# Moving the FFN residual accumulation of the first three batches from VectorE to ScalarE and GpSimd through a new SBUF staging tile

A Trainium2 kernel in raw Bass, reviewed for correctness before it was run.

## The reference

~~~python
import numpy as np
import jax
import jax.numpy as jnp
def _softmax(x, axis=-1):
    return jax.nn.softmax(x, axis=axis)
def _gelu(x):
    return jax.nn.gelu(x, approximate=True)
def _silu(x):
    return jax.nn.silu(x)
def _sigmoid(x):
    return jax.nn.sigmoid(x)
def _layernorm(x, axis=-1, eps=1e-05):
    m = jnp.mean(x, axis=axis, keepdims=True)
    v = jnp.var(x, axis=axis, keepdims=True)
    return (x - m) / jnp.sqrt(v + eps)
def _scatter_add(tgt, idx, src, axis=0):
    return tgt.at[idx].add(src)
def _segment_sum(src, seg, n):
    return jax.ops.segment_sum(src, seg, n)
kernel_name = 'mk_adaln_d1_jaxref_r4_51b11c'
def setup_inputs(seed: int=0):
    np.random.seed(seed)
    _w = jnp.asarray
    def _L0_attn_setup():
        import jax, jax.numpy as jnp
        import numpy as np
        EMBED_DIM = 256
        NUM_HEADS = 16
        HEAD_DIM = EMBED_DIM // NUM_HEADS
        key = jax.random.key(seed)
        k1, k2, k3, k4 = jax.random.split(key, 4)
        B, S, D = (2, 512, EMBED_DIM)
        x = jax.random.normal(k1, (B, S, D), dtype=jnp.float32)
        xpos = jax.random.randint(k2, (B, S), 0, 512, dtype=jnp.int32)
        qkv_w = jax.random.normal(k3, (3 * D, D), dtype=jnp.float32) * D ** (-0.5)
        proj_w = jax.random.normal(k4, (D, D), dtype=jnp.float32) * D ** (-0.5)
        proj_b = jnp.zeros((D,), dtype=jnp.float32)
        return {'x': x, 'xpos': xpos, 'qkv_w': qkv_w, 'proj_w': proj_w, 'proj_b': proj_b}
    _L0_attn_in = _L0_attn_setup()
    def _L0_ffn_setup():
        import jax, jax.numpy as jnp
        import numpy as np
        B, T, D, H, R, N = (16, 256, 256, 64, 64, 8)
        key = jax.random.key(seed)
        ks = jax.random.split(key, 8)
        s = lambda k, shape, fan: jax.random.normal(k, shape, jnp.float32) / np.sqrt(fan)
        return {'x': jax.random.normal(ks[0], (B, T, D), jnp.float32), 'W_base': s(ks[1], (D, D), D), 'b_base': jnp.zeros((D,), jnp.float32), 'W_enc': s(ks[2], (N, D, H), D), 'b_enc': jnp.zeros((N, H), jnp.float32), 'W_dec': s(ks[3], (N, H, D), H), 'b_dec': jnp.zeros((N, D), jnp.float32), 'W_down': s(ks[4], (N, D, R), D), 'b_down': jnp.zeros((N, R), jnp.float32), 'W_up': s(ks[5], (N, R, D), R), 'b_up': jnp.zeros((N, D), jnp.float32), 'connected_idx': jnp.arange(N, dtype=jnp.int32)}
    _L0_ffn_in = _L0_ffn_setup()
    _L0_c = _w((lambda *s: np.random.randn(*s).astype(np.float32) * 0.05)(4, 256))
    _L0_wmod = _w((lambda *s: np.random.randn(*s).astype(np.float32) * 0.05)(256, 6 * 256) * 256 ** (-0.5))
    _d = {'L0_attn_x': _L0_attn_in['x'], 'L0_attn_xpos': _L0_attn_in['xpos'], 'L0_attn_qkv_w': _L0_attn_in['qkv_w'], 'L0_attn_proj_w': _L0_attn_in['proj_w'], 'L0_attn_proj_b': _L0_attn_in['proj_b'], 'L0_ffn_W_base': _L0_ffn_in['W_base'], 'L0_ffn_b_base': _L0_ffn_in['b_base'], 'L0_ffn_W_enc': _L0_ffn_in['W_enc'], 'L0_ffn_b_enc': _L0_ffn_in['b_enc'], 'L0_ffn_W_dec': _L0_ffn_in['W_dec'], 'L0_ffn_b_dec': _L0_ffn_in['b_dec'], 'L0_ffn_W_down': _L0_ffn_in['W_down'], 'L0_ffn_b_down': _L0_ffn_in['b_down'], 'L0_ffn_W_up': _L0_ffn_in['W_up'], 'L0_ffn_b_up': _L0_ffn_in['b_up'], 'L0_ffn_connected_idx': _L0_ffn_in['connected_idx'], 'L0_c': _L0_c, 'L0_wmod': _L0_wmod}
    _x0 = _d['L0_attn_x']
    _d['L0_attn_x'] = jax.random.normal(jax.random.fold_in(jax.random.key(seed), 1), (4, 1024, 256), dtype=_x0.dtype)
    del _x0
    return _d
def reference(L0_attn_x, L0_attn_xpos, L0_attn_qkv_w, L0_attn_proj_w, L0_attn_proj_b, L0_ffn_W_base, L0_ffn_b_base, L0_ffn_W_enc, L0_ffn_b_enc, L0_ffn_W_dec, L0_ffn_b_dec, L0_ffn_W_down, L0_ffn_b_down, L0_ffn_W_up, L0_ffn_b_up, L0_ffn_connected_idx, L0_c, L0_wmod):
    def _L0_attn_ref(x, xpos, qkv_w, proj_w, proj_b):
        import jax, jax.numpy as jnp
        import numpy as np
        EMBED_DIM = 256
        NUM_HEADS = 16
        HEAD_DIM = EMBED_DIM // NUM_HEADS
        B, S, D = x.shape
        H, hd = (NUM_HEADS, D // NUM_HEADS)
        scale = hd ** (-0.5)
        qkv = x @ qkv_w.T
        qkv = qkv.reshape(B, S, 3, H, hd)
        qkv = jnp.transpose(qkv, (0, 3, 2, 1, 4))
        q, k, v = (qkv[:, :, 0], qkv[:, :, 1], qkv[:, :, 2])
        scores = jnp.einsum('bhqd,bhkd->bhqk', q, k) * scale
        probs = jax.nn.softmax(scores, axis=-1)
        out = jnp.einsum('bhqk,bhkd->bhqd', probs, v)
        out = jnp.transpose(out, (0, 2, 1, 3)).reshape(B, S, D)
        out = out @ proj_w.T + proj_b
        return out
    def _L0_ffn_ref(x, W_base, b_base, W_enc, b_enc, W_dec, b_dec, W_down, b_down, W_up, b_up, connected_idx):
        import jax, jax.numpy as jnp
        import numpy as np
        B, T, D, H, R, N = (16, 256, 256, 64, 64, 8)
        base = jnp.einsum('btd,de->bte', x, W_base) + b_base
        h = jax.nn.relu(jnp.einsum('btd,ndh->nbth', x, W_enc) + b_enc[:, None, None, :])
        recon = jnp.einsum('nbth,nhd->nbtd', h, W_dec) + b_dec[:, None, None, :]
        losses = jnp.mean((recon - x[None]) ** 2, axis=(2, 3))
        top1 = jnp.argmin(losses, axis=0)
        adp = connected_idx[top1]
        Wd, bd = (W_down[adp], b_down[adp])
        Wu, bu = (W_up[adp], b_up[adp])
        mid = jax.nn.relu(jnp.einsum('btd,bdr->btr', x, Wd) + bd[:, None, :])
        adapter_out = jnp.einsum('btr,brd->btd', mid, Wu) + bu[:, None, :]
        return base + adapter_out
    x = L0_attn_x
    mod = (_silu(L0_c) @ L0_wmod).reshape(L0_c.shape[0], 6, 1, -1)
    sa, ca, ga, sb, cb, gb = (mod[:, 0], mod[:, 1], mod[:, 2], mod[:, 3], mod[:, 4], mod[:, 5])
    ga = (2 * (ga >= 0) - 1) * jnp.maximum(jnp.abs(ga), 0.25)
    gb = (2 * (gb >= 0) - 1) * jnp.maximum(jnp.abs(gb), 0.25)
    h = _layernorm(x, axis=-1) * (1 + ca) + sa
    x = x + ga * _L0_attn_ref(h, L0_attn_xpos, L0_attn_qkv_w, L0_attn_proj_w, L0_attn_proj_b)
    h = _layernorm(x, axis=-1) * (1 + cb) + sb
    x = x + gb * _L0_ffn_ref(h, L0_ffn_W_base, L0_ffn_b_base, L0_ffn_W_enc, L0_ffn_b_enc, L0_ffn_W_dec, L0_ffn_b_dec, L0_ffn_W_down, L0_ffn_b_down, L0_ffn_W_up, L0_ffn_b_up, L0_ffn_connected_idx)
    return x
_drawn_inputs = setup_inputs
def setup_inputs(seed=0):
    import zlib
    import numpy as np
    out = dict(_drawn_inputs(seed))
    spreads = {'L0_attn_proj_b': (0.0, 0.565),
     'L0_ffn_b_base': (0.0, 0.316),
     'L0_ffn_b_enc': (0.0, 0.1),
     'L0_ffn_b_dec': (0.0, 0.1),
     'L0_ffn_b_down': (0.0, 0.472),
     'L0_ffn_b_up': (0.0, 0.343)}
    factors = {'L0_attn_qkv_w': 2.818, 'L0_attn_proj_w': 2.766}
    for name, (base, spread) in spreads.items():
        noise = np.random.default_rng([zlib.crc32(name.encode()), seed]).standard_normal(out[name].shape)
        drawn = base * np.exp(spread * noise) if base else spread * noise
        out[name] = jnp.asarray(drawn.astype(out[name].dtype))
    for name, factor in factors.items():
        out[name] = (out[name] * factor).astype(out[name].dtype)
    return out
~~~

## The kernel before

This version passed the check below.

Parts that the change does not touch are left out, as marked.

~~~python
from collections import Counter, deque
from contextlib import ExitStack
import concourse.bass as bass
from concourse import mybir
F = mybir.dt.float32
R = mybir.dt.float32r
I32 = mybir.dt.int32
U32 = mybir.dt.uint32
ACT = mybir.ActivationFunctionType
ALU = mybir.AluOpType
AX = mybir.AxisListType
NB, T, D = 4, 1024, 256
NH, HD = 16, 16
NE, H = 8, 64
QC = 48
QM = QC + 2
UB = 64
NU = UB * NB
NM = 32 * 8 * NB
EPS = 1e-5
PIECES = {"qk": 2, "v": 2, "proj": 2, "enc": 2, "half": 2, "base": 2, "mid": 2,
          "out": 2}
BANKED = {"modmm", "modT", "modT2", "ln1turn", "qk", "v", "mturn", "oturn", "atturn", "proj", "xturn", "enc", "gsq",
          "half", "base", "select", "mid", "out", "setupa", "setupb", "setupq", "setupc"}
SHORT = {"ln1turn", "mturn", "oturn", "atturn", "xturn", "select", "modT2"}
QUIET = {"oput", "oget", "orec", "osum", "onorm", "wbload", "gates", "ln1load", "ln1s", "ln1n", "prep", "prepb", "xload", "addx", "bn2", "ln2s", "ln2n", "xsq", "xhi", "xsp", "ehi", "elo", "wsplit", "wload", "sbc", "scale", "pick", "fetch"}
BURST = 3
SHARE = (1.3, 1.8, 1.8, 2.4)
LIGHT = 66
LEAD = 50
SPLIT = 2
MB, EB, XB = (0, 1, 2), (3, 4, 5), 6
SEQ = [(gi, c) for gi in range(4 * NB - 3) for c in range(2)]
SEQ += [(4 * NB - 3 + g, c) for c in range(2) for g in range(3)]
LAST = NB - 1
PARTED = (LAST - 1, LAST)
def plan():
# ... lines 38 to 45 left out
    for b in range(NB + 1):
        B = UB * b
# ... lines 48 to 451 left out
def adaln_block(nc, x, wqkvT, wpT, pb, wbase, bbase, wenc, benc, bencc, wdec, wdecT, bdecT,
                wdown, bdown, wup, bup, cidx, cT, wmod, consts, out):
    ctx = ExitStack()
    with ctx:
        def sb(name, shape, dt=F):
            return ctx.enter_context(nc.sbuf_tensor(name, shape, dt))
        def sem(name):
            return ctx.enter_context(nc.semaphore(name))
        pM = ctx.enter_context(nc.psum_tensor("pM", [128, 3, 512], F))
        pE = ctx.enter_context(nc.psum_tensor("pE", [128, 3, 512], F))
        pO = ctx.enter_context(nc.psum_tensor("pO", [128, 512], F))
        pX = ctx.enter_context(nc.psum_tensor("pX", [128, 512], F))
        modd = nc.dram_tensor("modd", [NB, 6 * D], F, kind="Internal").ap()
        outs = nc.dram_tensor("outs", [2, 2, 128, 512], F, kind="Internal").ap()
        wsum = nc.dram_tensor("wsum", [8, 512], F, kind="Internal").ap()
        QO = sb("QO", [128, 3, 2, T], R)
        KO = sb("KO", [128, 3, 2, T], R)
        V = sb("V", [128, 2, 8, NH, HD + 1])
        P = sb("P", [128, 3, 4, 512])
        hi = sb("hi", [128, T], R)
        lo = sb("lo", [128, T], R)
        osb = sb("osb", [128, 512])
        AT = sb("AT", [128, 2, T])
        asum = sb("asum", [128, 512])
        orow = sb("orow", [128, 32])
        xin = sb("xin", [128, 2, D])
        h1T = sb("h1T", [128, 2, T])
        h2f = sb("h2f", [128, 2, 512])
        h2h = sb("h2h", [128, 2, T], R)
        h2l = sb("h2l", [128, 2, T], R)
        x2 = sb("x2", [128, 8, D])
        Xr = sb("Xr", [128, 4, D])
        Xs = sb("Xs", [128, 4, 2, D + 2], R)
        Hs = sb("Hs", [128, 4, 4, 2, 128], R)
        mid = sb("mid", [128, 512])
        wqkv_s = sb("wqkv_s", [128, 2, 3 * D])
        wpg = sb("wpg", [128, 2, D])
        wbh = sb("wbh", [128, 2, D], R)
# ... lines 490 to 559 left out
        S = Steps()
        nth, turn = S.nth, S.turn
        s_full = [sem(f"full{i}") for i in range(7)]
        s_free = [sem(f"free{i}") for i in range(7)]
        s_pv = sem("pv")
        s_sgexp, s_hi, s_qh, s_ql, s_osb, s_xsq = (sem(n) for n in ("sgexp", "hi", "qh", "ql", "osb", "xsq"))
        s_sg, s_modT, s_gates, s_zero = (sem(n) for n in ("sg", "modT", "gates", "zero"))
        s_mv1, s_xn0, s_mxc, s_mv2, s_XL = (sem(n) for n in ("mv1", "xn0", "mxc", "mv2", "XL"))
        s_be, s_bT, s_nbe, s_pl, s_pick, s_idx, s_vlink = (
            sem(n) for n in ("be", "bT", "nbe", "pl", "pick", "idx", "vlink"))
        s_rsum, s_at = sem("rsum"), sem("at")
        s_Hh, s_Hl, s_HL, s_Xh, s_Xl = (sem(n) for n in ("Hh", "Hl", "HLd", "Xh", "Xl"))
        s_fill, s_rs1, s_xn, s_mhl, s_rs2, s_X = (sem(n) for n in ("fill", "rs1", "xn", "mhl", "rs2", "X"))
        s_modT2, s_sbc, s_wd = (sem(n) for n in ("modT2", "sbc", "wd"))
        s_hh, s_hl, s_hL, s_wen, s_wdn, s_wdL = (
            sem(n) for n in ("hh", "hl", "hL", "wen", "wdn", "wdL"))
        s_wpg, s_wbg, s_x2, s_xone, s_wug, s_plink = (sem(n) for n in ("wpg", "wbg", "x2", "xone", "wug", "plink"))
        d_cst, d_cT, d_wmod0, d_wmod1, d_wqkv, d_kone, d_modd = (
            sem("d_" + n) for n in ("cst", "cT", "wmod0", "wmod1", "wqkv", "kone", "modd"))
        d_xin0 = [sem(f"d_xin{k}") for k in range(4)]
        d_xin, d_bc, d_sel, d_wd, d_wdn, d_wb, d_wp, d_outs = (
            sem("d_" + n) for n in ("xin", "bc", "sel", "wd", "wdn", "wb", "wp", "outs"))
        d_at, d_orow, d_sums, d_asum = (sem("d_" + n) for n in ("at", "orow", "sums", "asum"))
        d_x2 = [sem(f"d_x2{k}") for k in range(4)]
        d_out = [sem(f"d_out{k}") for k in range(4)]
        d_w = [sem(f"d_w{i}") for i in range(11)]
        d_op = [sem(f"d_op{g}") for g in range(4)]
        d_op0 = [[sem(f"d_opp{w}{half}") for half in range(2)] for w in range(2)]
        d_m = [[sem(f"d_m{i}{j}") for j in range(4)] for i in range(2)]
        def bank(s):
            i = turn[s][0]
            return pM[:, i, :] if i < 3 else pE[:, i - 3, :] if i < 6 else pX[:, :]
# ... lines 592 to 600 left out
        def fills(s):
            return s_full[turn[s][0]], 1
        def empties(s):
            return s_free[turn[s][0]], 1
        def landed(gi):
            return d_op[gi % 4], 16 * 12 * (gi // 4 + (gi % 4 > 0))
        def hidden_of(b, h):
            return nbe if (b, h) == (LAST, 1) else mid
        def operand(buf, gi, j, rows, sl):
            base = 64 * (j % 2)
            return buf[base:base + rows, gi % 3, j // 2, sl]
        def maximum(i):
# ... lines 613 to 616 left out
            return hq, 2 * jp + 1 - r % 2, r // 4, r // 2 % 2
        def move(gi, w, i, src, sl=slice(0, T)):
            par, r = divmod(i, 3)
            row, p0 = 64 * w + 32 * par, 64 * par + 16 * r
# ... lines 621 to 635 left out
            return hi, lo
        def split(b, k, c):
            return (s_hL, k - 1) if b == LAST and k > 1 else (s_hl, 4 * b + 2 * (k // 2) + c + 1)
        def hidden(b, t):
            return (s_HL, t - 3) if b == LAST and t > 3 else (s_Hl, nth["ehi", b, t])
        def thrice(mm, o, xh, xl, wh, wl, start, stop):
            mm(o, xh, wh, start, False)
            mm(o, xh, wl, False, False)
            return mm(o, xl, wh, False, stop)
        def alone(b, th):
            return (b, th) == (LAST, 0)
        def begun(s):
            return s[1] == LAST and s[2] > 1
        def step(s):
            return s if isinstance(s[0], tuple) else (s, 0)
        def tensor(e):
            pe = Waits(e)
            def mm(o, lhsT, rhs, start=True, stop=True):
                return e.matmul(o, lhsT, rhs, start=start, stop=stop)
            for s in S.list:
                s, piece = step(s)
                kind = s[0]
                if s in turn and piece == 0 and not (kind == "proj" and begun(s)):
                    pe.wait_ge(*vacant(s))
                    o = bank(s)
                elif s in turn:
                    o = bank(s)
                if kind == "E":
                    u, j = s[1:]
                    hq, kb = divmod(u, 8)
                    gi, c = SEQ[hq]
# ... lines 667 to 840 left out
                elif kind == "select":
                    b = s[1]
                    L = o[0:1, 0:8]
# ... lines 844 to 911 left out
        def scalar(e):
# ... lines 913 to 915 left out
            for s in S.list:
# ... lines 917 to 952 left out
                elif kind == "modmm":
                    j = s[1]
                    act.wait_ge(*full(*s))
                    e.activation(modr[:, 512 * j:512 * j + 512], bank(s)[0:NB, :], ACT.Copy).then_inc(*empties(s))
                elif kind == "ln1turn":
                    b, k = s[1:]
# ... lines 959 to 963 left out
                    for c in range(2):
                        a = e.activation(h1T[:, c, 256 * k:256 * k + 256], bank(s)[:, 256 * c:256 * c + 256],
                                         ACT.Identity, bias=modT[:, c, b:b + 1], scale=modT[:, 2 + c, b:b + 1])
                    a.then_inc(*empties(s))
                elif kind == "qk" and last:
                    b, g, half = s[1:]
# ... lines 970 to 980 left out
                    else:
                        e.activation(lo[:, cs].bitcast(F), bank(s), ACT.Identity, scale=qscale).then_inc(*empties(s))
                elif kind == "v" and last:
                    b, k = s[1:]
# ... lines 985 to 988 left out
                    e.activation(V[:, b % 2, 2 * k:2 * k + 2, :, 0:HD],
                                 bank(s).rearrange("p (t h e) -> p t h e", t=2, e=HD),
                                 ACT.Copy).then_inc(*empties(s))
                elif kind == "atturn":
                    act.wait_ge(*full("proj", LAST - 1, 3))
                    act.wait_ge(*full(*s))
                    e.activation(AT[64:128, 1, 512:1024], bank(s)[64:128, :], ACT.Copy).then_inc(*empties(s))
                elif kind == "xturn":
                    b, k = s[1:]
# ... lines 998 to 1007 left out
                    e.activation(h2f[:, c, :], bank(s), ACT.Identity, bias=modT2[:, c, b:b + 1],
                                 scale=modT2[:, 2 + c, b:b + 1],
                                 accum_out=xbar[:, c, th:th + 1]).then_inc(*empties(s))
                elif kind == "xhi" and s[1] < LAST:
                    b, k = s[1:]
                    c, th = k % 2, k // 2
                    act.wait_ge(*(full("out", b - 1, 3) if b else landed(1)))
                    act.wait_ge(*emptied("xturn", b, k))
                    e.activation(h2h[:, c, 512 * th:512 * th + 512], h2f[:, c, :], ACT.Copy).then_inc(s_hh, 1)
                elif kind == "xsp" and not alone(s[1], s[2] // 2):
                    b, k = s[1:]
# ... lines 1019 to 1024 left out
                    t0 = 2 * (k % 2)
                    e.activation(Xs[:, t0:t0 + 2, 0, 0:D], Xr[:, t0:t0 + 2, :], ACT.Copy).then_inc(s_Xh, 1)
                elif kind == "ehi" and not alone(s[1], s[2] // 4):
                    b, t = s[1:]
# ... lines 1029 to 1034 left out
                    e.activation(Hs[:, t % 4, :, 0, :], h2f[:, t % 2, :].rearrange("p (a n) -> p a n", a=4),
                                 ACT.Copy).then_inc(s_Hh, 1)
                elif kind == "xsq" and not alone(*s[1:]):
                    b, th = s[1:]
                    for c in range(2):
                        act.wait_ge(*emptied("xturn", b, 2 * th + c))
                        act.wait_ge(s_wbg, b + 1)
                        act.wait_ge(s_xsq, 4 * b + 2 * th + c)
                        e.activation(junkx[:, :], h2f[:, c, :], ACT.Square,
                                     accum_out=xsq[:, 2 * th + c:2 * th + c + 1]).then_inc(s_xsq, 1)
                elif kind == "mid" and last:
                    b, h = s[1:]
                    if (b, h) == (LAST, 1):
                        act.wait_ge(s_zero, 3)
                    elif (b, h) != (0, 0):
                        pb_, ph = (b, 0) if h else (b - 1, 1)
                        act.wait_ge(*full("out", pb_, 2 * ph + 1))
                    act.wait_ge(d_sel, 48 * (b + 1))
                    act.wait_ge(*full(*s))
                    e.activation(hidden_of(b, h)[0:H, :], bank(s)[0:H, :], ACT.Relu, bias=bdn[:, 0:1]).then_inc(*empties(s))
        def vector(e):
            dve = Waits(e)
            link = Link(s_vlink)
            def experts():
                dve.wait_ge(d_w[10], 16)
                e.tensor_copy(connf[:, :], conni[:, :]).then_inc(*link.up())
                dve.wait_ge(*link.now())
                e.tensor_scalar(sel[:, 4, :], connf[:, :], 0.0, 8.0, ALU.is_lt, ALU.mult).then_inc(*link.up())
                dve.wait_ge(*link.now())
                e.tensor_tensor(connf[:, :], connf[:, :], sel[:, 4, :], ALU.add).then_inc(*link.up())
                dve.wait_ge(*link.now())
                e.tensor_scalar(connf[:, :], connf[:, :], 0.0, 7.0, ALU.max, ALU.min).then_inc(*link.up())
                dve.wait_ge(*link.now())
            def squares(b):
                if b:
                    dve.wait_ge(*full("select", b - 1))
                dve.wait_ge(s_xsq, 4 * b + 4)
                e.tensor_reduce(xsq1[:, :], xsq[:, :], AX.X, ALU.add).then_inc(s_pick, 1)
            e.memset(mid[H:H + 1, :], 1.0).then_inc(s_zero, 1)
            e.memset(pO[:, :], 0.0).then_inc(s_zero, 1)
            for s in S.list:
# ... lines 1076 to 1078 left out
                if kind == "M":
# ... lines 1080 to 1084 left out
                    e.tensor_reduce(mx[:, hq % 2, k:k + 1, kh], bank(s), AX.X, ALU.max,
                                    negate=True).then_inc(*empties(s))
                elif kind == "mmax":
                    hq = s[1]
# ... lines 1089 to 1097 left out
                elif kind == "oturn":
# ... lines 1099 to 1104 left out
                    e.tensor_tensor(dst, v[:, :, :, 0:HD],
                                    rec[:, :, :].unsqueeze(3).to_broadcast([128, 4, 4, HD]),
                                    ALU.mult).then_inc(*empties(s))
                elif kind == "open":
                    dve.wait_ge(s_sgexp, 1)
                    e.tensor_scalar(sg[:, 1, :], sg[:, 0, :], 1.0, None, ALU.add).then_inc(*link.up())
                    dve.wait_ge(*link.now())
                    e.reciprocal(sg[:, 2, :], sg[:, 1, :]).then_inc(*link.up())
# ... lines 1113 to 1115 left out
                elif kind == "modT":
                    dve.wait_ge(*full(*s))
                    v = modT[:, :, :].rearrange("p a b -> p (a b)")
                    e.tensor_copy(v[:, 0:8], bank(s)[:, 0:8]).then_inc(s_modT, 1)
                    e.tensor_scalar(v[:, 8:16], bank(s)[:, 8:16], 1.0, None, ALU.add).then_inc(*empties(s))
                elif kind == "be":
                    e.memset(be[:, :, :], 0.0).then_inc(*link.up())
# ... lines 1123 to 1150 left out
                elif kind == "qk" and last and 4 * s[1] + s[2] < SPLIT:
# ... lines 1152 to 1155 left out
                    e.scalar_tensor_tensor(out=lo_[:, cs], in0=bank(s), scalar=qscale,
                                           in1=hi_[:, cs].bitcast(F), op0=ALU.mult,
                                           op1=ALU.subtract).then_inc(*empties(s))
                elif kind == "proj" and last:
                    b, k = s[1:]
                    sl = x2[:, 2 * k:2 * k + 2, :]
                    dve.wait_ge(s_x2, 4 * b + k + 1)
                    dve.wait_ge(*full(*s))
                    e.tensor_tensor(sl, bank(s).rearrange("p (t n) -> p t n", t=2), sl,
# ... lines 1165 to 1187 left out
                elif kind == "modT2":
# ... lines 1189 to 1191 left out
                    e.tensor_copy(modT2[:, :, :].rearrange("p a b -> p (a b)"),
                                  bank(s)[:, 0:16]).then_inc(*empties(s))
                    dve.wait_ge(*emptied(*s))
                    e.engine_nop().then_inc(s_modT2, 1)
# ... lines 1196 to 1206 left out
                elif kind == "scale":
# ... lines 1208 to 1212 left out
                    e.scalar_tensor_tensor(out=wd[:, :, D], in0=sbc[:, :], scalar=-2.0, in1=wdc[:, :], op0=ALU.mult,
                                           op1=ALU.add).then_inc(s_sbc, 1)
                elif kind == "enc" and last:
                    b, t = s[1:]
# ... lines 1217 to 1223 left out
                    dve.wait_ge(*full(*s))
                    e.tensor_tensor(h2f[:, t % 2, :], bank(s), nbe[:, :], ALU.max).then_inc(*empties(s))
                    if (b, t) == (LAST, 7):
                        dve.wait_ge(*emptied(*s))
                        e.memset(nbe[H:H + 1, :], 1.0).then_inc(s_zero, 1)
                elif kind == "half" and last:
# ... lines 1230 to 1233 left out
                    e.tensor_tensor_reduce(junk[:, :], bank(s)[:, 0:D + 2], wd[:, p, :], 1.0, 0.0, ALU.mult, ALU.add,
                                           acc[:, th, 0, p:p + 1]).then_inc(*empties(s))
                    dve.wait_ge(*emptied(*s))
                elif kind == "gsq":
                    b, i, th = s[1:]
                    if (b, i, th) == (LAST, 0, 1):
                        squares(b)
                        e.tensor_reduce(ps[:, :], acc[:, 0, :, :].rearrange("p s x -> p x s"), AX.X,
                                        ALU.add).then_inc(*link.up())
                        dve.wait_ge(*link.now())
                        e.tensor_tensor(pl8a[:, :, :], ps[:, :].unsqueeze(2).to_broadcast([128, 4, 2]),
# ... lines 1245 to 1248 left out
                    for p in (2 * i, 2 * i + 1):
                        for r in range(2):
                            dve.wait_ge(*link.now())
                            n = 256 * (p % 2) + 128 * r
                            a = e.tensor_tensor_reduce(junk[:, 0:128], bank(s)[:, n:n + 128], ww[:, p, :], r + 1.0, 0.0,
                                                       ALU.mult, ALU.add, acc[:, th, 1 + r, p:p + 1])
                            a.then_inc(*(empties(s) if p % 2 and r else link.up()))
                    dve.wait_ge(*emptied(*s))
                elif kind == "xhi" and alone(s[1], s[2] // 2):
# ... lines 1258 to 1271 left out
                elif kind == "xsq" and alone(*s[1:]):
                    b = s[1]
                    for c in range(2):
                        dve.wait_ge(*emptied("xturn", b, c))
                        dve.wait_ge(s_wbg, b + 1)
                        dve.wait_ge(s_xsq, 4 * b + c)
                        e.tensor_tensor_reduce(junkx[:, :], h2f[:, c, :], h2f[:, c, :], 1.0, 0.0, ALU.mult, ALU.add,
                                               xsq[:, c:c + 1]).then_inc(s_xsq, 1)
                elif kind == "ehi" and alone(s[1], s[2] // 4):
                    b, t = s[1:]
                    for x in sums(b - 1, 1):
                        dve.wait_ge(*full(*x))
                    dve.wait_ge(*emptied("enc", b, t))
                    dve.wait_ge(s_Hh, nth[s] - 1)
                    e.tensor_copy(Hs[:, t, :, 0, :], h2f[:, t % 2, :].rearrange("p (a n) -> p a n", a=4)).then_inc(s_Hh, 1)
                elif kind == "elo":
                    b, t = s[1:]
                    dve.wait_ge(s_Hh, nth["ehi", b, t])
                    e.tensor_tensor(Hs[:, t % 4, :, 1, :], h2f[:, t % 2, :].rearrange("p (a n) -> p a n", a=4),
                                    Hs[:, t % 4, :, 0, :].bitcast(F), ALU.subtract).then_inc(s_HL, 1)
                elif kind == "base" and last:
                    b, k = s[1:]
                    sl = x2[:, 2 * k:2 * k + 2, :]
                    dve.wait_ge(*full(*s))
                    e.tensor_tensor(sl, bank(s).rearrange("p (t n) -> p t n", t=2), sl,
                                    ALU.add).then_inc(*empties(s))
                elif kind == "pick":
                    b = s[1]
                    for x in sums(b, 1):
                        dve.wait_ge(*emptied(*x))
                    if b == 0:
                        experts()
                    if b < LAST:
                        squares(b)
                    part = acc[:, 1, :, :] if b == LAST else acc[:, :, :, :].rearrange("p h s x -> p (h s) x")
                    e.tensor_reduce(ps[:, :], part.rearrange("p s x -> p x s"), AX.X, ALU.add).then_inc(*link.up())
                    dve.wait_ge(*link.now())
                    e.tensor_tensor(pl8[:, :, :], ps[:, :].unsqueeze(2).to_broadcast([128, 4, 2]),
# ... lines 1310 to 1326 left out
                elif kind == "select":
# ... lines 1328 to 1332 left out
                    e.tensor_scalar(sel[:, 0, :], bank(s)[0:1, 0:8], -1.0 / (T * D), None,
                                    ALU.mult).then_inc(*empties(s))
                    dve.wait_ge(*emptied(*s))
                    e.max(sel[:, 1, :], sel[:, 0, :]).then_inc(*link.up())
                    dve.wait_ge(*link.now())
                    e.max_index(selu[:, :], sel[:, 1, :], sel[:, 0, :]).then_inc(*link.up())
                    dve.wait_ge(*link.now())
                    e.tensor_copy(sel[:, 2, 0:1], selu[:, 0:1]).then_inc(*link.up())
                    dve.wait_ge(*link.now())
                    e.tensor_scalar(sel[:, 3, :], iota8, sel[:, 2, 0:1], None, ALU.is_equal).then_inc(*link.up())
                    dve.wait_ge(*link.now())
                    e.tensor_tensor_reduce(sel[:, 4, :], sel[:, 3, :], connf[:, :], 1.0, 0.0, ALU.mult, ALU.add,
                                           sel[:, 5, 0:1]).then_inc(*link.up())
                    dve.wait_ge(*link.now())
                    e.tensor_copy(seli[:, :], sel[:, 5, 0:1]).then_inc(s_idx, 1)
                elif kind == "out" and last:
                    b, k = s[1:]
                    sl = x2[:, 2 * k:2 * k + 2, :]
                    dve.wait_ge(*full(*s))
                    if b in PARTED:
                        dve.wait_ge(*emptied("base", b, k))
                    e.tensor_tensor(sl, bank(s).rearrange("p (t n) -> p t n", t=2), sl,
                                    ALU.add).then_inc(*empties(s))
                elif kind == "setupa":
                    dve.wait_ge(*full(*s))
                    dve.wait_ge(d_w[3], 16)
                    e.tensor_tensor(bT[:, :, :], bank(s)[:, 0:16].rearrange("p (c n) -> p c n", c=2), bdT[:, :, :],
                                    ALU.add).then_inc(*empties(s))
                    dve.wait_ge(*emptied(*s))
                    e.engine_nop().then_inc(s_bT, 1)
                    e.tensor_scalar(bTm[:, :, :], bT[:, :, :], -2.0, None, ALU.mult).then_inc(s_bT, 1)
                    e.tensor_tensor(bTq[:, :, :], bT[:, :, :], bT[:, :, :], ALU.mult).then_inc(s_bT, 1)
                elif kind == "setupb":
                    dve.wait_ge(*full(*s))
                    for p in range(4):
                        a = e.scalar_tensor_tensor(out=pl8[:, p, :], in0=bank(s)[:, 10 * p:10 * p + 2], scalar=2.0,
                                                   in1=bmask, op0=ALU.mult, op1=ALU.mult)
                    a.then_inc(*empties(s))
                    dve.wait_ge(*emptied(*s))
                    e.tensor_reduce(wdc[:, :], pl8[:, :, :], AX.X, ALU.add)
                    e.memset(wd[:, :, D + 1], 0.0).then_inc(*link.up())
                elif kind == "setupq":
                    dve.wait_ge(*full(*s))
                    e.tensor_scalar(trow[:, :], bank(s)[0:1, 0:8], float(T), None, ALU.mult).then_inc(*empties(s))
                elif kind == "setupc":
                    dve.wait_ge(*full(*s))
                    for k in range(2):
                        a = e.tensor_scalar(ww[:, :, 64 * k:64 * k + 64],
                                            bank(s).rearrange("p (a b) -> p a b", a=4)[:, :, 64 * k:64 * k + 64],
                                            bmask[:, k:k + 1], None, ALU.mult)
                    a.then_inc(*empties(s))
        def gpsimd(e):
            pool = Waits(e)
# ... lines 1386 to 1390 left out
            e.memset(Xs[:, :, 1, D:].bitcast(F), 0.0)
            e.memset(Xs[:, :, 0, D:].bitcast(F), 1.0).then_inc(s_xone, 1)
            for s in S.list:
                s, piece = step(s)
                kind = s[0]
                if kind == "ln1s":
                    b, k = s[1:]
                    pool.wait_ge(s_mv1, nth[s])
                    e.tensor_scalar(rs1[:, k, 0, :], mv1[:, k, :, 1], EPS, None, ALU.add).then_inc(*link.up())
                    pool.wait_ge(*link.now())
                    e.tensor_tensor(rs1[:, k, 1, :], rs1[:, k, 0, :], nh[:, 0:2], ALU.pow).then_inc(s_rs1, 1)
# ... lines 1402 to 1409 left out
                elif s == ("gates", 0):
                    pool.wait_ge(*emptied("modmm", 1))
                    pool.wait_ge(*emptied("modmm", 2))
                    e.tensor_scalar(modr[:, 1024:1280], modr[:, 1024:1280], 1.0, None, ALU.add).then_inc(*link.up())
                elif kind == "gates":
                    k, i = divmod(s[1] - 1, 4)
# ... lines 1416 to 1418 left out
                    if i == 0:
                        e.tensor_scalar(sign, gate, 0.0, 2.0, ALU.is_ge, ALU.mult).then_inc(*link.up())
                        pool.wait_ge(*link.now())
                        e.tensor_scalar(sign, sign, -1.0, None, ALU.add).then_inc(*link.up())
                    elif i == 1:
                        e.tensor_tensor(size, gate, sign, ALU.mult).then_inc(*link.up())
# ... lines 1425 to 1452 left out
                elif kind == "prep":
# ... lines 1454 to 1456 left out
                    e.tensor_tensor(wpg[:, :, :], wpg[:, :, :], bc[:, 0:1, :].to_broadcast([128, 2, D]),
                                    ALU.mult).then_inc(s_wpg, 1)
                    pool.wait_ge(s_wpg, b + 1)
                    pool.wait_ge(d_w[7], 16)
                    e.tensor_tensor(bc[:, 0, :], pbb[:, :], bc[:, 0, :], ALU.mult).then_inc(*link.up())
# ... lines 1462 to 1468 left out
                elif kind == "prepb":
# ... lines 1470 to 1476 left out
                    pool.wait_ge(*link.now())
                    e.tensor_copy(wbh[:, :, :], wbg).then_inc(*link.up())
                    pool.wait_ge(*link.now())
                    e.tensor_tensor(wbl[:, :, :], wbg, wbh[:, :, :].bitcast(F), ALU.subtract).then_inc(s_wbg, 1)
                elif kind == "wsplit":
                    c = s[1]
# ... lines 1483 to 1491 left out
                    e.tensor_tensor(Xs[:, t0:t0 + 2, 1, 0:D], Xr[:, t0:t0 + 2, :], Xs[:, t0:t0 + 2, 0, 0:D].bitcast(F),
                                    ALU.subtract).then_inc(s_Xl, 1)
                elif kind == "ehi" and not (s[1] == LAST and s[2] > 3):
                    b, t = s[1:]
                    pool.wait_ge(s_Hh, nth[s])
                    e.tensor_tensor(Hs[:, t % 4, :, 1, :], h2f[:, t % 2, :].rearrange("p (a n) -> p a n", a=4),
                                    Hs[:, t % 4, :, 0, :].bitcast(F), ALU.subtract).then_inc(s_Hl, 1)
                elif kind == "xhi" and s[1] < LAST:
                    b, k = s[1:]
                    c, th = k % 2, k // 2
                    sl = slice(512 * th, 512 * th + 512)
                    if b:
                        pool.wait_ge(*full("out", b - 1, 3))
                    pool.wait_ge(s_hh, nth[s])
                    e.tensor_tensor(h2l[:, c, sl], h2f[:, c, :], h2h[:, c, sl].bitcast(F), ALU.subtract).then_inc(s_hl, 1)
                elif kind == "addx":
                    b, k = s[1:]
                    pool.wait_ge(d_x2[k], 16 * (b + 1))
                    pool.wait_ge(*link.now())
                    for t in (2 * k, 2 * k + 1):
                        a = e.tensor_tensor(x2[:, t, :], x2[:, t, :], bc[:, 0, :], ALU.add)
                    a.then_inc(s_x2, 1)
                elif kind == "ln2s":
                    b, k = s[1:]
                    t0 = 2 * k
                    pool.wait_ge(s_mv2, nth[s])
                    e.tensor_scalar(rs2[:, 0, t0:t0 + 2], mv2[:, t0:t0 + 2, 1], EPS, None, ALU.add).then_inc(*link.up())
                    pool.wait_ge(*link.now())
                    e.tensor_tensor(rs2[:, 1, t0:t0 + 2], rs2[:, 0, t0:t0 + 2], nh[:, 0:2],
                                    ALU.pow).then_inc(s_rs2, 1)
                elif kind == "ln2n" and s[1] < LAST:
# ... lines 1523 to 1542 left out
                elif kind == "fetch":
# ... lines 1544 to 1552 left out
                    pool.wait_ge(d_w[9], 16)
                    e.tensor_tensor(wug[H:H + 1, :], wug[H:H + 1, :], bbr[H:H + 1, :], ALU.add).then_inc(*link.up())
                    pool.wait_ge(*link.now())
                    e.tensor_tensor(wug[:, :], wug[:, :], bc[0:H + 1, 3, :], ALU.mult).then_inc(s_wug, 1)
        def sync(e):
            sp = Waits(e)
# ... lines 1559 to 1570 left out
            for s in S.list:
# ... lines 1572 to 1587 left out
                elif kind == "copy" and s[1]:
# ... lines 1589 to 1596 left out
                    if gi >= 3:
                        sp.wait_ge(*full("E", 8 * SEQ.index((gi - 3, 1)) + 7, 3))
                    e.dma_start(*move(gi, w, i, thirds(gi, w))).then_inc(landed(gi)[0], 16)
                elif kind == "oput":
# ... lines 1601 to 1637 left out
                elif kind == "wbload":
                    b = s[1]
                    sp.wait_ge(s_xsq, 4 * b)
                    e.dma_start(wbg, wbase.rearrange("(c p) n -> p c n", p=128)).then_inc(d_wb, 16)
                elif kind == "mturn":
                    hq = s[1]
# ... lines 1644 to 1654 left out
                elif kind == "prep":
                    b = s[1]
                    if b:
                        sp.wait_ge(*full("proj", b - 1, 3))
                    e.dma_start(wpg[:, :, :], wpT.rearrange("(c p) n -> p c n", p=128)).then_inc(d_wp, 16)
                    sp.wait_ge(d_modd, 16)
                    if b:
                        sp.wait_ge(s_wug, b)
                    for k, o in enumerate((512, 768, 1024, 1280)):
                        e.dma_start(bc[:, k, :],
# ... lines 1665 to 1670 left out
                elif kind == "xload":
# ... lines 1672 to 1674 left out
                    else:
                        sp.wait_ge(*full("ln1turn", 0, k))
                    e.dma_start(x2[:, 2 * k:2 * k + 2, :], x_tiles[b, :, 2 * k:2 * k + 2, :]).then_inc(d_x2[k], 16)
                elif kind == "fetch":
                    b = s[1]
                    sp.wait_ge(s_idx, b + 1)
                    v = e.value_load(seli[0:1, 0:1], min_val=0, max_val=7)
                    if b:
                        sp.wait_ge(*full("out", b - 1, 3))
                        sp.wait_ge(*emptied("mid", b - 1, 1))
                    e.dma_start(wdn[:, :, :], wdown[bass.ds(v, 1), :, :].rearrange(
                        "a (c p) r -> p (a c) r", p=128)).then_inc(d_wdn, 16)
                    e.dma_start(bdn[:, :], bdown[bass.ds(v, 1), :].rearrange("a r -> r a")).then_inc(d_sel, 16)
                    e.dma_start(wug[0:H, :], wup[bass.ds(v, 1), :, :].rearrange("a r n -> (a r) n")).then_inc(d_sel, 16)
                    e.dma_start(wug[H:H + 1, :], bup[bass.ds(v, 1), :]).then_inc(d_sel, 16)
                elif kind == "out" and piece == 1:
                    b, k = s[1:]
                    sp.wait_ge(*emptied(*s))
                    e.dma_start(out_tiles[b, :, 2 * k:2 * k + 2, :], x2[:, 2 * k:2 * k + 2, :]).then_inc(d_out[k], 16)
            for k in range(4):
                sp.wait_ge(d_out[k], 16 * NB)
        block = ctx.enter_context(nc.Block())
        block.tensor(tensor)
        block.scalar(scalar)
        block.vector(vector)
        block.gpsimd(gpsimd)
        block.sync(sync)
def kernel(**inputs):
    import numpy as np
    import concourse.bacc as bacc
    from concourse.bass_utils import run_bass_kernel_spmd as run
    g = {k: np.asarray(v) for k, v in inputs.items()}
    p = "L0_ffn_"
# ... lines 1708 to 1713 left out
    wenc = g[p + "W_enc"].transpose(1, 0, 2).reshape(D, NE * H)
    wdec = g[p + "W_dec"].reshape(NE * H, D)
    benc = g[p + "b_enc"].reshape(1, NE * H)
    wqkvT = g["L0_attn_qkv_w"].T
    qk = wqkvT[:, :2 * D].reshape(D, 2, 4, 2, 2, HD).transpose(0, 2, 1, 4, 5, 3).reshape(D, 2 * D)
    arrays = [
        ("x", g["L0_attn_x"]), ("wqkvT", np.concatenate([qk, wqkvT[:, 2 * D:]], 1)), ("wpT", g["L0_attn_proj_w"].T),
        ("pb", g["L0_attn_proj_b"].reshape(1, D)), ("wbase", g[p + "W_base"]),
        ("bbase", g[p + "b_base"].reshape(1, D)), ("wenc", wenc), ("benc", benc),
        ("bencc", benc.reshape(4, 128).T), ("wdec", wdec), ("wdecT", wdec.T), ("bdecT", g[p + "b_dec"].T),
        ("wdown", g[p + "W_down"]), ("bdown", g[p + "b_down"]), ("wup", g[p + "W_up"]),
        ("bup", g[p + "b_up"]), ("cidx", g[p + "connected_idx"].reshape(1, NE)),
        ("cT", g["L0_c"].T), ("wmod", g["L0_wmod"]), ("consts", consts),
    ]
    arrays = {f"in_{n}": np.ascontiguousarray(a) for n, a in arrays}
    nc = bacc.Bacc("TRN2", target_bir_lowering=False, num_devices=1, dynamic_dma_scratch_size=4096)
    args = [nc.dram_tensor(n, a.shape, mybir.dt.from_np(a.dtype), kind="ExternalInput").ap()
            for n, a in arrays.items()]
    out = nc.dram_tensor("out_0", (NB, T, D), F, kind="ExternalOutput").ap()
    adaln_block(nc, *args, out)
    r = run(nc, [arrays], core_ids=[0])
    return r.results[0]["out_0"]
~~~

## The change

For batches before the last, the "out" and "base" PSUM results no longer go through a VectorE add into `x2`. ScalarE copies the bank into a staging tile `xadd`, which releases the bank, and GpSimd adds `xadd` into `x2`. A new semaphore `s_added` counts the finished adds, frees the staging tile and gates the output DMA. The 2 KiB per partition for `xadd` comes from halving the dynamic DMA scratch.

~~~diff
--- before.py
+++ after.py
@@ -470,8 +470,9 @@
         P = sb("P", [128, 3, 4, 512])
         hi = sb("hi", [128, T], R)
         lo = sb("lo", [128, T], R)
         osb = sb("osb", [128, 512])
+        xadd = sb("xadd", [128, 512])
         AT = sb("AT", [128, 2, T])
         asum = sb("asum", [128, 512])
         orow = sb("orow", [128, 32])
         xin = sb("xin", [128, 2, D])
@@ -572,9 +573,10 @@
         s_fill, s_rs1, s_xn, s_mhl, s_rs2, s_X = (sem(n) for n in ("fill", "rs1", "xn", "mhl", "rs2", "X"))
         s_modT2, s_sbc, s_wd = (sem(n) for n in ("modT2", "sbc", "wd"))
         s_hh, s_hl, s_hL, s_wen, s_wdn, s_wdL = (
             sem(n) for n in ("hh", "hl", "hL", "wen", "wdn", "wdL"))
-        s_wpg, s_wbg, s_x2, s_xone, s_wug, s_plink = (sem(n) for n in ("wpg", "wbg", "x2", "xone", "wug", "plink"))
+        s_wpg, s_wbg, s_x2, s_xone, s_wug, s_plink, s_added = (
+            sem(n) for n in ("wpg", "wbg", "x2", "xone", "wug", "plink", "added"))
         d_cst, d_cT, d_wmod0, d_wmod1, d_wqkv, d_kone, d_modd = (
             sem("d_" + n) for n in ("cst", "cT", "wmod0", "wmod1", "wqkv", "kone", "modd"))
         d_xin0 = [sem(f"d_xin{k}") for k in range(4)]
         d_xin, d_bc, d_sel, d_wd, d_wdn, d_wb, d_wp, d_outs = (
@@ -647,8 +649,11 @@
         def begun(s):
             return s[1] == LAST and s[2] > 1
         def step(s):
             return s if isinstance(s[0], tuple) else (s, 0)
+        sums_of = [x for x, piece in map(step, S.list) if x[0] in ("out", "base") and piece and x[1] < LAST]
+        def added(s):
+            return sums_of.index(s) + 1
         def tensor(e):
             pe = Waits(e)
             def mm(o, lhsT, rhs, start=True, stop=True):
                 return e.matmul(o, lhsT, rhs, start=start, stop=stop)
@@ -1051,8 +1056,12 @@
                         act.wait_ge(*full("out", pb_, 2 * ph + 1))
                     act.wait_ge(d_sel, 48 * (b + 1))
                     act.wait_ge(*full(*s))
                     e.activation(hidden_of(b, h)[0:H, :], bank(s)[0:H, :], ACT.Relu, bias=bdn[:, 0:1]).then_inc(*empties(s))
+                elif kind in ("out", "base") and last and s[1] < LAST:
+                    act.wait_ge(*full(*s))
+                    act.wait_ge(s_added, added(s) - 1)
+                    e.activation(xadd[:, :], bank(s), ACT.Copy).then_inc(*empties(s))
         def vector(e):
             dve = Waits(e)
             link = Link(s_vlink)
             def experts():
@@ -1288,9 +1297,9 @@
                     b, t = s[1:]
                     dve.wait_ge(s_Hh, nth["ehi", b, t])
                     e.tensor_tensor(Hs[:, t % 4, :, 1, :], h2f[:, t % 2, :].rearrange("p (a n) -> p a n", a=4),
                                     Hs[:, t % 4, :, 0, :].bitcast(F), ALU.subtract).then_inc(s_HL, 1)
-                elif kind == "base" and last:
+                elif kind == "base" and last and s[1] == LAST:
                     b, k = s[1:]
                     sl = x2[:, 2 * k:2 * k + 2, :]
                     dve.wait_ge(*full(*s))
                     e.tensor_tensor(sl, bank(s).rearrange("p (t n) -> p t n", t=2), sl,
@@ -1344,9 +1353,9 @@
                     e.tensor_tensor_reduce(sel[:, 4, :], sel[:, 3, :], connf[:, :], 1.0, 0.0, ALU.mult, ALU.add,
                                            sel[:, 5, 0:1]).then_inc(*link.up())
                     dve.wait_ge(*link.now())
                     e.tensor_copy(seli[:, :], sel[:, 5, 0:1]).then_inc(s_idx, 1)
-                elif kind == "out" and last:
+                elif kind == "out" and last and s[1] == LAST:
                     b, k = s[1:]
                     sl = x2[:, 2 * k:2 * k + 2, :]
                     dve.wait_ge(*full(*s))
                     if b in PARTED:
@@ -1503,8 +1512,15 @@
                     if b:
                         pool.wait_ge(*full("out", b - 1, 3))
                     pool.wait_ge(s_hh, nth[s])
                     e.tensor_tensor(h2l[:, c, sl], h2f[:, c, :], h2h[:, c, sl].bitcast(F), ALU.subtract).then_inc(s_hl, 1)
+                elif kind in ("out", "base") and piece and s[1] < LAST:
+                    b, k = s[1:]
+                    sl = x2[:, 2 * k:2 * k + 2, :].rearrange("p t n -> p (t n)")
+                    pool.wait_ge(*emptied(*s))
+                    if kind == "out" and b in PARTED:
+                        pool.wait_ge(s_added, added(("base", b, k)))
+                    e.tensor_tensor(sl, xadd[:, :], sl, ALU.add).then_inc(s_added, 1)
                 elif kind == "addx":
                     b, k = s[1:]
                     pool.wait_ge(d_x2[k], 16 * (b + 1))
                     pool.wait_ge(*link.now())
@@ -1688,9 +1704,9 @@
                     e.dma_start(wug[0:H, :], wup[bass.ds(v, 1), :, :].rearrange("a r n -> (a r) n")).then_inc(d_sel, 16)
                     e.dma_start(wug[H:H + 1, :], bup[bass.ds(v, 1), :]).then_inc(d_sel, 16)
                 elif kind == "out" and piece == 1:
                     b, k = s[1:]
-                    sp.wait_ge(*emptied(*s))
+                    sp.wait_ge(*((s_added, added(s)) if b < LAST else emptied(*s)))
                     e.dma_start(out_tiles[b, :, 2 * k:2 * k + 2, :], x2[:, 2 * k:2 * k + 2, :]).then_inc(d_out[k], 16)
             for k in range(4):
                 sp.wait_ge(d_out[k], 16 * NB)
         block = ctx.enter_context(nc.Block())
@@ -1725,9 +1741,9 @@
         ("bup", g[p + "b_up"]), ("cidx", g[p + "connected_idx"].reshape(1, NE)),
         ("cT", g["L0_c"].T), ("wmod", g["L0_wmod"]), ("consts", consts),
     ]
     arrays = {f"in_{n}": np.ascontiguousarray(a) for n, a in arrays}
-    nc = bacc.Bacc("TRN2", target_bir_lowering=False, num_devices=1, dynamic_dma_scratch_size=4096)
+    nc = bacc.Bacc("TRN2", target_bir_lowering=False, num_devices=1, dynamic_dma_scratch_size=2048)
     args = [nc.dram_tensor(n, a.shape, mybir.dt.from_np(a.dtype), kind="ExternalInput").ap()
             for n, a in arrays.items()]
     out = nc.dram_tensor("out_0", (NB, T, D), F, kind="ExternalOutput").ap()
     adaln_block(nc, *args, out)
~~~

## The check

The check is the build for the chip, then a run in the instruction-level simulator with its race detector on. The run must end, and the outputs must be finite and agree with the reference within bounds. The ways it can end:

A. it passes
B. a data race: two accesses to the same memory (SBUF, PSUM or DRAM) that nothing orders, a PSUM bank conflict among them
C. a semaphore race: a wait that different increments can meet, or an increment or clear that is not ordered with a wait and can change what the wait sees
D. deadlock or hang: instructions wait on each other for ever, whether the build finds the cycle, the simulator stops, or the run times out
E. NaN or inf turns up in an output or on the way
F. wrong values: finite, but they differ from the reference by more than the check allows
G. a read of memory that was never written or still holds another tile's data, or an access out of bounds
H. the build refuses the kernel: no space, an operand or instruction that the hardware rules do not allow, or a check of the builder such as low-precision accumulation
I. the chip stops the program with an error

## The review, before the run

**`xadd`, one buffer.** ScalarE writes it and GpSimd reads it.
- Read after write: `pool.wait_ge(*emptied(*s))` waits for the increment attached to the ScalarE copy itself.
- Write after read: `act.wait_ge(s_added, added(s) - 1)` holds copy n until add n-1 has completed. The first copy waits for 0, as `s_xsq` waits already do for `b == 0`.

**`s_added` counts.** Only GpSimd increments it, once per entry of `sums_of`. That list uses the same filter as the engines: second piece, "out" or "base", batch below `LAST`. With "base" separate only in `PARTED`, there are 12 "out" steps and 4 "base" steps, so it ends at 16. Add n cannot start before copy n, and copy n follows add n-1, so increments are strictly ordered and each wait names one add.

**`x2`, base then out for batch 2.** Both adds are now on GpSimd. The Trainium skill's GPSIMD Engine Reference says program order is no barrier between the Q7 cores. Here `pool.wait_ge(s_added, added(("base", b, k)))` orders them explicitly, and the `xadd` chain does too.

**`x2` against VectorE.** The "proj" add and the bn2 statistics stay on VectorE. GpSimd waits on `s_mv2` in "ln2s" and then runs "ln2n" for the same batch. The "base" and "out" matmuls come later through xturn, `h2h` and `mid`. The GpSimd add therefore follows those accesses.

**`x2` against DMA.** The store waits on `(s_added, added(s))`, not on `emptied`, which now means only that the bank was copied. The reload's wait is in an omitted line, presumably `d_out[k]`. It needed store completion before the change as well. "addx" waits on `d_x2[k]`, and the next "proj" waits on `s_x2`.

**PSUM banks.** Each turn still has one consumer and one increment of `s_free`, now from ScalarE. TensorE's `vacant(s)` is unchanged. VectorE skips these steps through `s[1] == LAST`, so no second engine reads the bank and no increment is doubled.

**Lost VectorE ordering.** In its "out" and "base" steps VectorE no longer waits for `full("out")` or `full("base")` below `LAST`. Any later VectorE write that silently relied on that would be exposed, chiefly the last batch's "xhi" into `h2h`/`h2l`, whose waits are partly omitted. The visible siblings wait explicitly, as in `full("out", b - 1, 3)`. TensorE runs in list order, so a wait on the last batch's xturn also implies that batch 2's earlier matmuls finished.

**Deadlock.** The new edges at one list position run TensorE, ScalarE, GpSimd, SP. The new `s_added` waits look only backwards. A cycle would need an existing forward wait: GpSimd stuck before "out" on something after it, for example "prepb" listed ahead of the "out" steps it waits for. "addx" of the next batch depends on a reload that SP issues after the "out" store, so its natural place is later. No visible line creates a cycle.

**Shapes and numerics.** `x2[:, 2k:2k+2, :]` flattens to a contiguous [128, 512], matching `xadd` and the bank. All are fp32, and a Copy followed by an add equals the old add. GpSimd touches only SBUF, as the Trainium skill's PSUM page requires. `xadd` is fully written before each read.

**Space.** `xadd` costs 512 × 4 = 2048 bytes per partition, and the scratch drops from 4096 to 2048, so the sum is unchanged. The Trainium skill's SBUF page describes that carve-out as the software descriptor ring. Visible DMAs are issued from SP, including the register-offset "fetch" loads. A large GpSimd DMA in an omitted line, or a builder minimum on the size, would be the risk. One more semaphore brings the visible total to about 125, below the 256 on the core, of which some are reserved.

The least trusted place is the VectorE ordering that used to come for free, together with GpSimd's list order around "prepb" and "out". Both partly sit in omitted lines, but the visible waits argue that they hold.

Chances: A 74%, B 8%, C 2%, D 6%, E 1%, F 2%, G 1%, H 5%, I 1%.

Forecast: A

## The result

The version passed the check. It also gave the right result on a Trainium2 chip.

## Which parts matter

Each of these was run through the same check:

- the change without its part at lines 1055 to 1055 (from `def vector(e):`) of the kernel before: deadlocked ("DeadlockException: Deadlock detected! / simulate(): machine quiescent with 55 timeline(s) still parked — deadlock: /   core 0 I-11639: parked on SemWait { wait: SyncWait { sync_type: semaphore, id: 105, ant_name: Some("full5"), wait_mode: sem_ge_imm, wait_value: Some(161), wait_reg: None }, receive_overhead_ns: 7 }")
- the change without its part at lines 1507 to 1507 (from `elif kind == "addx":`) of the kernel before: deadlocked ("DeadlockException: Deadlock detected! / simulate(): machine quiescent with 46 timeline(s) still parked — deadlock: /   core 0 I-11700: parked on SemWait { wait: SyncWait { sync_type: semaphore, id: 102, ant_name: Some("full2"), wait_mode: sem_ge_imm, wait_value: Some(171), wait_reg: None }, receive_overhead_ns: 7 }")

## Why

**The bank release.** For batches below `LAST`, VectorE now skips "out" and "base" because of `s[1] == LAST`. The only release left for those turns of the banks is ScalarE's `e.activation(xadd[:, :], bank(s), ACT.Copy).then_inc(*empties(s))`. It stands where the VectorE add's `.then_inc(*empties(s))` stood, so each turn keeps one reader and one increment.

The run without the ScalarE part settles that it is needed: it deadlocked. In that version TensorE fills the bank of the first such "out" and no engine increments its `s_free` for that turn. GpSimd, at the same list position, stops at `pool.wait_ge(*emptied(*s))`. TensorE stops later, at the latest at the next `pe.wait_ge(*vacant(s))` for that bank. The printed waiter needs `full5` at 161, a fill that never comes. The message does not name its engine.

**The staging tile.** There is one `xadd` for all the sums. ScalarE's copy n waits on `act.wait_ge(s_added, added(s) - 1)`. GpSimd's add n waits on the release attached to copy n and then increments `s_added`. The two engines therefore alternate strictly.

The run without the GpSimd part deadlocked, as this loop through `s_added` predicts. The first copy waits for 0 and passes. ScalarE's copy for the second entry of `sums_of` then waits for 1, which nothing supplies. It keeps its bank, so TensorE stops at the latest at the next `vacant` wait for that bank. SP, at the first "out" store, waits on `s_added` as well. The tool printed a waiter on `full2` at 171.

Had `added(s) - 1` been `added(s)`, ScalarE would wait for an add that itself waits for that copy, and the kernel would hang (not run). Without the wait, copy n could overwrite `xadd` while add n-1 reads it, a race (not run).

**The numbering.** `sums_of` is built from `S.list` by piece, name and batch, and every engine walks the same list. `PIECES` gives "out" and "base" two pieces, so a true `piece` selects the second. Only GpSimd increments `s_added`, one add after another, so a count names one add. The total of 16 (12 "out", 4 "base") depends on the left-out plan, but the ordering does not.

**Batch 2's two sums.** "base" and "out" both update the same slice of `x2` on GpSimd. The line `pool.wait_ge(s_added, added(("base", b, k)))` orders them. If "base" precedes "out" in the list, as that line expects, the `xadd` chain already implies this: the "out" copy waits for every earlier add. Removing the line alone might therefore change nothing (not run).

**The store.** For "out" below `LAST`, `emptied` now means only that the bank was copied. SP waits on `(s_added, added(s))` for `b < LAST` and keeps `emptied(*s)` for the last batch, where VectorE still finishes the sum. The old wait kept for every batch would let the store read `x2` during GpSimd's add (not run).

**Numbers and space.** Bank, `xadd` and `x2` are fp32, so a copy and then an add gives the same sum. `xadd` takes 512 × 4 = 2048 bytes per partition, exactly what the scratch gives up, and the build accepted it.

**Not settled.** No run has `xadd` together with `dynamic_dma_scratch_size=4096`, so it is unknown whether the build needed that room. No run drops the `s_added` waits singly. The race detector reported no access left unordered by VectorE's dropped waits in the executed schedule, but which left-out lines order those accesses cannot be read here.

## On a chip

A simulator pass by itself does not show that the halved `dynamic_dma_scratch_size=2048` is enough for the DMAs on silicon, or that each engine pair keeps its order under real timing. The chip run gave the right result, which answers this for that run. This rests on the code and the reported result; nothing shown says how much of the scratch is used.

## The review in hindsight

The forecast of A was right. The deciding step was following two signals separately: "Each turn still has one consumer and one increment of `s_free`, now from ScalarE", and "copy n follows add n-1, so increments are strictly ordered". The two runs with a part left out show that both halves are needed, since removing either engine's half deadlocks the kernel; they do not test the ordering itself.

The review also saw that `emptied` had changed its meaning for the store, and that the base-before-out order was covered twice. Its main worries, VectorE's lost waits and the place of "prepb" in GpSimd's order, concerned lines that are partly left out. The check found no fault there.

One small looseness: the total of 16 increments was stated as a fact, although the separate "base" steps are only inferred from `PARTED`. The argument did not need the total.

## What to carry to other kernels

When the reader of a PSUM bank moves to another engine, check that the new reader releases the bank exactly once and that the old one skips exactly the same steps; here the kernel without the new reader deadlocked. When a single staging tile links two engines, trace its return signal as well: without the add that raises `s_added`, the second copy could never start. When the final write moves to another engine, find every wait that used the old signal to mean "result ready" and move it to the new one.
